# A change to a kernel

A Trainium2 kernel in raw Bass. Each change is traced through the code before it is run; then its result is given, and at the end why.

## The inputs

From the reference program:

~~~python
kernel_name = 'mk_early_fusion_d1_tok_img512_r4_4e34ba'
~~~

The reference program's inputs, by name, type and shape:

~~~text
x: float32 [8, 518, 518, 3]
txt: float32 [8, 77, 128]
L0_tok_conv_w: float32 [16, 16, 15, 128]
L0_tok_conv_b: float32 [128]
L0_tok_gamma: float32 [128]
L0_tok_beta: float32 [128]
L0_tok_dense_w: float32 [128, 128]
L0_tok_dense_b: float32 [128]
L0_attn_W_in: float32 [128, 1536]
L0_attn_b_in: float32 [1536]
L0_attn_W_out: float32 [512, 128]
L0_attn_b_out: float32 [128]
L0_ffn_pos_w: float32 [128, 1, 3]
L0_ffn_pos_b: float32 [128]
L0_ffn_qkv_w: float32 [384, 128]
L0_ffn_qkv_b: float32 [384]
L0_ffn_wo_w: float32 [128, 128]
L0_ffn_wo_b: float32 [128]
~~~

## The kernel

This version passes the check below. Parts that the changes do not touch are left out, as marked.

~~~python
from contextlib import ExitStack
import concourse.bass as bass
from concourse import mybir
B, IMG, CH = 8, 518, 3
P, D = 16, 128
G = (IMG - P) // P + 1
TXT = 77
L = G * G + TXT
NT = (L + 127) // 128
NPT = G * G // 128
LP = NT * 128
LAST = L - (NT - 1) * 128
U = P + 2
UV = U * CH
KU = 2 * UV
NK = U // 2
HA, DK = 8, 64
NP = HA // 2
HF, DF = 8, 16
TOK_EPS, EPS = 1e-3, 1e-5
NEG = -3.0e38
# ... lines 22 to 35 left out
def fill(name, c):
    n = FILLS.index(name)
    return n % 2, c * PER_CYCLE[n % 2] + n // 2
STEPS = 2 * NT
TILES = {2 + (NT - 1) * hh + max(i - 1, 0): [] for hh in range(2) for i in range(NT)}
for _hh in range(2):
    for _i in range(NT):
        TILES[2 + (NT - 1) * _hh + max(_i - 1, 0)].append(NT * _hh + _i)
NB = len(TILES)
HALF = 512
MAIN = 2 * HALF
TAIL = L - MAIN
def blocks(step):
# ... lines 49 to 103 stand in the diff
    ALU = mybir.AluOpType
    ACT = mybir.ActivationFunctionType
    AX = mybir.AxisListType
    ctx = ExitStack()
    with ctx:
        def sb(name, shape, dt=f32):
            return ctx.enter_context(nc.sbuf_tensor(name, shape, dt))
        def sem(name):
            return ctx.enter_context(nc.semaphore(name))
# ... lines 113 to 129 left out
        Wp = sb("Wp", [D, 3, 2, DK])
        O = sb("O", [128, NT, HA, DK])
        stack = sb("stack", [128, 2, HF, LP], bf16)
        qk = sb("qk", [128, 3, LP])
# ... lines 134 to 137 left out
        xT = sb("xT", [128, LP])
        xpT = sb("xpT", [128, LP])
# ... lines 140 to 146 stand in the diff
        st = sb("st", [128, NT, 6])
        mv = sb("mv", [128, NT, 2])
# ... lines 149 to 154 left out
        rinv = sb("rinv", [128, 2])
        top = sb("top", [128, 3, 16])
        negtop = sb("negtop", [128, 3])
# ... lines 158 to 170 left out
        logit_ps = ctx.enter_context(nc.psum_tensor("logit_ps", [128, 3 * HALF], f32))
        causal_ps = ctx.enter_context(nc.psum_tensor("causal_ps", [128, 4 * HALF], f32))
        out_ps = ctx.enter_context(nc.psum_tensor("out_ps", [128, HALF], f32))
        ring = [logit_ps, causal_ps]
        score_ps = causal_ps[:, 0:MAIN]
        turn_ps = [causal_ps[:, MAIN + HALF * i:MAIN + HALF * i + HALF] for i in (0, 1)]
        causal_sums = out_ps[:, 0:2 * DK]
        sparse_sums = out_ps[:, 2 * DK:2 * DK + NT * (DF + 1)].rearrange("p (t e) -> p t e", t=NT)
# ... lines 179 to 201 left out
        score_done = sem("score_done")
        score_free = sem("score_free")
        rowmax = sem("rowmax")
        turn_done = sem("turn_done")
        turn_free = sem("turn_free")
        sum_done = sem("sum_done")
        sum_free = sem("sum_free")
        causal_v = sem("causal_v")
# ... lines 210 to 214 left out
        logit_free = sem("logit_free")
        top8 = sem("top8")
# ... lines 217 to 223 stand in the diff
        frecip = sem("frecip")
        out2_done = sem("out2_done")
        out2_free = sem("out2_free")
        stored = sem("stored")
        held_v = sem("held_v")
        held_g = sem("held_g")
# ... lines 230 to 232 left out
            buf, n = fill(name, c)
            eng.wait_ge(ring_free[buf], n + 2)
# ... lines 235 to 243 stand in the diff
        conv_v = conv_w.rearrange("h w c d -> w c h d")
        FIRST_LOADS, ALL_LOADS = 17, 19
# ... lines 246 to 248 left out
        def _(sp):
# ... lines 250 to 265 left out
            for s, (du, dv) in enumerate(SHIFTS):
                for par in range(2):
                    ph0 = (par - du) % 2
                    t0 = (ph0 + du) // 2
                    for c in range(CH):
                        first = par * UV + dv * CH + c
# ... lines 272 to 300 left out
            def cycle(c, first, last):
# ... lines 302 to 315 left out
                for a, which in enumerate((Q_PARTS, K_PARTS)):
                    for r, s in enumerate(which):
                        sp.dma_start(stack[DF * r:DF * r + DF, a, :, :],
                                     scratch[a, s].rearrange("(h d) t -> d h t", h=HF)).then_inc(stacked, 16)
# ... lines 320 to 325 left out
            sp.wait_ge(stored, B * 32 + 16)
        @block.gpsimd
        def _(pool):
            nc.gpsimd.memset(stage[:, 0:5 * NK * D], 0.0).then_inc(zeroed, 1)
            nc.gpsimd.memset(ident[:, :], 0.0).then_inc(held_g, 1)
            nc.gpsimd.memset(mask_b[:, :], 0.0).then_inc(held_g, 1)
            nc.gpsimd.memset(X[0:32, 0, 0:UV], 0.0).then_inc(held_g, 1)
            nc.gpsimd.memset(H[:, NT - 1, :], 0.0).then_inc(h_free, 1)
            nc.gpsimd.memset(xpT[:, L:LP], 0.0).then_inc(held_g, 1)
            nc.gpsimd.memset(Vf[:, :, :, DF:DF + 1], 1.0).then_inc(held_g, 1)
            pool.wait_ge(held_g, 5)
            nc.gpsimd.affine_select(out=ident[:, :], in_=ident[:, :], compare_op=ALU.not_equal, fill=1.0,
                                    base=0, pattern=[[-1, 128]], channel_multiplier=1).then_inc(consts, 1)
            nc.gpsimd.affine_select(out=mask_b[:, :], in_=mask_b[:, :], compare_op=ALU.is_ge, fill=MASK,
                                    base=0, pattern=[[-1, 128]], channel_multiplier=1).then_inc(consts, 1)
            pool.wait_ge(consts, 2)
            nc.gpsimd.tensor_copy(ident_b[:, :], ident[:, :]).then_inc(consts, 1)
            pool.wait_ge(fold_loaded, 16 * 30)
            nc.gpsimd.tensor_tensor(Wf[0:KU], fold[0:KU, 0], fold[0:KU, 1], ALU.add).then_inc(setup_g, 1)
# ... lines 345 to 354 stand in the diff
                    for r in range(4):
# ... lines 356 to 372 stand in the diff
            return ring[buf], ring_done[buf]
        def chunks(start, width):
# ... lines 375 to 377 left out
        def _(pe):
            def transposes(dst, src_of, n, rows=128):
                for t in range(n):
                    last = nc.tensor.transpose(dst[0:rows, 128 * t:128 * t + 128], src_of(t), ident[:, :])
# ... lines 382 to 401 left out
            def tokens(c):
                for name in tok_order():
                    kind, i = name
                    acc, done = fill_wait(pe, name, c)
# ... lines 406 to 408 left out
                    elif kind == "Y":
# ... lines 410 to 413 left out
                        last.then_inc(done, 1)
                    elif kind == "ZT":
                        pe.wait_ge(z_ready, c + 1)
                        transposes(acc, lambda t: X1[:, t, :], NPT).then_inc(done, 1)
                    else:
# ... lines 419 to 422 left out
                        last.then_inc(done, 1)
                acc, done = fill_wait(pe, "X1T", c)
                pe.wait_ge(x1_ready, c + 1)
                transposes(acc, lambda t: X1[:, t, :], NT).then_inc(done, 1)
                wait_copied(pe, "X1T", c)
                pe.sem_inc(held_pe, 1)
            def turn(base, n, srcs, ptlen=None):
                pe.wait_ge(turn_free, base + (n + 1))
                bank = turn_ps[n % 2]
                for j, src in enumerate(srcs):
                    w = src.shape[-1]
                    last = nc.tensor.transpose(bank[0:w, 128 * j:128 * j + 128], src, ident[:, :])
# ... lines 435 to 464 stand in the diff
                        for c0, c1 in chunks(0, L):
                            last = nc.tensor.matmul(logit_ps[:, c0:c1], stack[:, 0, h, 128 * i:128 * i + 128],
                                                    stack[:, 1, h, c0:c1], start=True, stop=True)
                        last.then_inc(logit_done, 1)
                    elif event in ("proj_q", "proj_k"):
                        s = int(event == "proj_k")
                        if s == 0:
                            pe.wait_ge(wp_loaded, c * (NP * 48) + (p * 48 + 48))
                        pe.wait_ge(score_free, score_number(c, p, s) + 1)
                        w = Wp[:, s, :, :].rearrange("c h d -> c (h d)")
                        for c0, c1 in chunks(0, MAIN):
                            last = nc.tensor.matmul(score_ps[:, c0:c1], w, xT[:, c0:c1], start=True, stop=True)
                        last.then_inc(score_done, 1)
                    elif event == "proj_v":
                        pe.wait_ge(score_free, score_number(c, p, 2) + 1)
                        w = Wp[:, 2, :, :].rearrange("c h d -> c (h d)")
                        for t in range(NPT):
                            last = nc.tensor.matmul(score_ps[:, 128 * t:128 * t + 128],
# ... lines 483 to 489 stand in the diff
                            last = nc.tensor.matmul(turn_ps[g % 2][:, 128 * s:128 * s + 128], w, xT[:, MAIN:LP],
                                                    start=True, stop=True)
                        last.then_inc(turn_done, 1)
                        pe.wait_ge(turn_free, base + (g + 2))
                        w = Wp[:, 2, :, :].rearrange("c h d -> c (h d)")
                        nc.tensor.matmul(turn_ps[(g + 1) % 2][:, 0:128], xT[:, MAIN:LP], w, start=True, stop=True
                                         ).then_inc(turn_done, 1)
# ... lines 497 to 510 stand in the diff
                                nc.tensor.matmul(bank[:, 0:TAIL], ident_b[:, :], mask_b[:, 0:TAIL],
                                                 start=False, stop=True).then_inc(turn_done, 1)
                            width = min(128 * (i + 1), MAIN)
                            for c0, c1 in chunks(HALF * j, width):
                                diagonal = i < NT - 1 and c1 == HALF * j + width
                                last = nc.tensor.matmul(score_ps[:, c0:c1], q,
                                                        qk[rows, 1, c0 - HALF * j:c1 - HALF * j],
# ... lines 518 to 520 left out
                            if i < NT - 1:
                                d0 = HALF * j + 128 * i
# ... lines 523 to 558 stand in the diff
                pe.wait_ge(out2_free, (c - 1) * 2 + 2)
                for t in range(NT):
# ... lines 561 to 563 left out
            def projections(c, first):
                pe.wait_ge(sum_free, c * (NP * NB) + (NP * NB + 1))
                if not first:
                    pe.wait_ge(out2_free, (c - 1) * 2 + 3)
                for f in range(NT // 3):
                    acc, done = fill_wait(pe, ("OT", f), c)
                    transposes(acc, lambda t: Oflat[:, 128 * (12 * f + t):128 * (12 * f + t) + 128], 12
                               ).then_inc(done, 1)
                acc, done = fill_wait(pe, "RES", c)
# ... lines 573 to 579 left out
                last.then_inc(done, 1)
                acc, done = fill_wait(pe, "X2T", c)
                pe.wait_ge(x2_ready, c + 1)
                transposes(acc, lambda t: X1[:, t, :], NT).then_inc(done, 1)
                pe.wait_ge(pos_v, c * 3 + 3)
                for s, name in enumerate(("FQ", "FK")):
                    acc, done = fill_wait(pe, name, c)
                    for c0, c1 in chunks(0, LP):
                        last = nc.tensor.matmul(acc[:, c0:c1], WT[:, s, :], xpT[:, c0:c1], start=True, stop=True)
                    last.then_inc(done, 1)
                acc, done = fill_wait(pe, "FV", c)
# ... lines 591 to 593 left out
                last.then_inc(done, 1)
            def sparse_inputs(c):
# ... lines 596 to 618 stand in the diff
            def taken(name, c):
                buf, n = fill(name, c)
                act.wait_ge(ring_done[buf], n + 1)
                return ring[buf], ring_free[buf]
            def seed(c, k, n):
# ... lines 624 to 626 left out
                nc.scalar.activation(rstd[:, 0:n], rstd[:, 0:n], ACT.Exp, scale=-0.5).then_inc(seeded, 1)
            def tokens(c):
                for i in range(NPT):
                    acc, free = taken(("XT", i), c)
                    nc.scalar.copy(XT[0:KU, i % 2, 0:128 * NK], acc[0:KU, 0:128 * NK]).then_inc(free, 1)
                seed(c, 0, NPT)
                acc, free = taken(("ZT", 0), c)
                nc.scalar.copy(xT[:, 0:128 * NPT], acc[:, 0:128 * NPT]).then_inc(free, 1)
# ... lines 635 to 692 stand in the diff
                            nc.scalar.activation(PB[:, MAIN:L], tail[:, :], ACT.Exp, bias=negmax[:, s, 0:1],
                                                 scale=1.0, accum_out=rowsum[:, s, 1:2])
                        for j, t in enumerate(TILES[n]):
                            o, width = HALF * j, min(128 * (t % NT + 1), MAIN)
                            last = nc.scalar.activation(PB[:, o:o + width], score_ps[:, o:o + width], ACT.Exp,
# ... lines 698 to 726 stand in the diff
            def projections(c):
                for f in range(NT // 3):
                    acc, free = taken(("OT", f), c)
                    nc.scalar.copy(OTs[:, 1536 * f:1536 * f + 1536], acc[:, 0:1536]).then_inc(free, 1)
                seed(c, 2, NT)
                acc, free = taken("X2T", c)
                nc.scalar.copy(xT[:, :], acc[:, 0:LP]).then_inc(free, 1)
                for s, name in enumerate(("FQ", "FK")):
                    acc, free = taken(name, c)
                    scale = D ** -0.5 if s == 0 else 1.0
                    nc.scalar.activation(qkf[:, s, :], acc[:, 0:LP], ACT.Identity, bias=fqkv[:, s:s + 1],
                                         scale=scale)
                    nc.scalar.activation(parts[:, s, 0, :], acc[:, 0:LP], ACT.Identity, bias=fqkv[:, s:s + 1],
                                         scale=scale).then_inc(free, 1)
                acc, free = taken("FV", c)
# ... lines 742 to 762 stand in the diff
            def taken(name, c):
                buf, n = fill(name, c)
# ... lines 765 to 770 left out
            for q in range(NP):
# ... lines 772 to 774 left out
            nc.vector.tensor_scalar(gW[:, :], dW[:, :], cols[:, 0:1], None, ALU.mult).then_inc(setup_v, 1)
            nc.vector.tensor_scalar(bqkv[:, :, 0], bqkv[:, :, 0], DK ** -0.5, None, ALU.mult).then_inc(setup_v, 1)
            nc.vector.tensor_scalar(fqkv[:, 0:1], fqkv[:, 0:1], D ** -0.5, None, ALU.mult).then_inc(setup_v, 1)
# ... lines 778 to 787 left out
            def layernorm(src, dst, n, eps, c, k, ready):
                base = 7 * k
# ... lines 790 to 802 left out
                nc.vector.tensor_tensor(w, w, y, ALU.mult).then_inc(ln_v, 1)
                dve.wait_ge(ln_v, c * 21 + (base + 5))
                nc.vector.tensor_scalar(w, w, -0.5, 1.5, ALU.mult, ALU.add).then_inc(ln_v, 1)
                dve.wait_ge(ln_v, c * 21 + (base + 6))
                nc.vector.tensor_tensor(y, y, w, ALU.mult).then_inc(ln_v, 1)
                dve.wait_ge(ln_v, c * 21 + (base + 7))
# ... lines 809 to 812 left out
            def tokens(c):
# ... lines 814 to 825 left out
                dve.wait_ge(x1_ready, c + 1)
                nc.vector.tensor_tensor(H[:, :, :], H[:, :, :], X1[:, :, :], ALU.add).then_inc(res_v, 1)
# ... lines 828 to 837 stand in the diff
                def wait_step():
# ... lines 839 to 848 stand in the diff
                                                       ALU.min)
                    else:
                        for j, t in enumerate(TILES[n]):
                            o, width = HALF * j, 128 * (t % NT + 1)
                            last = nc.vector.reduce_max(negmax[:, s, j:j + 1], score_ps[:, o:o + width], AX.X,
# ... lines 854 to 875 stand in the diff
                        hold(dve, logit_done, T + 1, held_v)
# ... lines 877 to 903 stand in the diff
                dve.wait_ge(frecip, (c - 1) * HF + (h + 1))
                nc.vector.tensor_tensor(Oc[:, :, :].rearrange("p t (h d) -> p t h d", h=HF)[:, :, h, :],
                                        sparse_sums[:, :, 0:DF], rden[:, :].unsqueeze(2).broadcast_to((128, NT, DF)),
                                        ALU.mult).then_inc(head_free, 1)
            def output(c):
                normalise(c, HF - 1)
# ... lines 910 to 912 left out
                nc.vector.tensor_tensor(OUTB[:, :, :].rearrange("p t d -> p (t d)"), ring[1][:, 0:LP],
                                        H1[:, :, :].rearrange("p t d -> p (t d)"), ALU.add).then_inc(out2_free, 1)
            def projections(c):
# ... lines 916 to 927 left out
                nc.vector.scalar_tensor_tensor(xpT[:, 1:L], xT[:, 0:L - 1], cols[:, 2:3], xpT[:, 1:L],
                                               ALU.mult, ALU.add).then_inc(pos_v, 1)
                dve.wait_ge(pos_v, c * 3 + 2)
                nc.vector.scalar_tensor_tensor(xpT[:, 0:L - 1], xT[:, 1:L], cols[:, 4:5], xpT[:, 0:L - 1],
                                               ALU.mult, ALU.add).then_inc(pos_v, 1)
                for a, name in enumerate(("FQ", "FK")):
                    wait_copied(dve, name, c)
                    nc.vector.tensor_tensor(qkf[:, a, :], qkf[:, a, :], parts[:, a, 0, :], ALU.subtract
# ... lines 936 to 938 left out
                    dve.wait_ge(split_v, c * 6 + (3 * a + 2))
# ... lines 940 to 958 stand in the diff
        "L0_ffn_pos_b", "L0_ffn_qkv_w", "L0_ffn_qkv_b", "L0_ffn_wo_w", "L0_ffn_wo_b"]
def kernel(**inputs):
# ... lines 961 to 965 left out
    for name in _INS:
        a = np.ascontiguousarray(inputs[name])
        arrays[f"in_{name}"] = a
        args.append(nc.dram_tensor(f"in_{name}", a.shape, mybir.dt.from_np(a.dtype), kind="ExternalInput").ap())
    args.append(nc.dram_tensor("out_0", (B, L, D), mybir.dt.float32, kind="ExternalOutput").ap())
# ... lines 971 to 973 left out
~~~

## The check

Each version is built for the chip and then run in the instruction-level simulator with its race detector on. The run must end, and the outputs must be finite and agree with the reference within bounds. A version can fail by a data race, a semaphore race, a deadlock, NaN or inf, wrong values, a read of memory that it has not written, or a refusal by the build. The simulator fills memory that was never written with NaN and refuses most reads of bytes that still belong to an earlier tile.

## Change 1, to the kernel above

~~~diff
--- before.py
+++ after.py
@@ -49,55 +49,57 @@
     return [(t, k, HALF * j + 128 * k) for j, t in enumerate(TILES[step]) for k in range(t % NT + 1)]
 def fours(items):
     return [items[g:g + 4] for g in range(0, len(items), 4)]
-def round_events(sparse, causal, first):
-    ev = []
-    for n in range(STEPS):
-        if sparse:
-            ev.append(("logits", n))
-        if causal and n == 0:
-            ev.append(("proj_q", 0))
-        if causal and n == 1:
-            ev.append(("proj_v", 0))
-        if causal and n - 1 in TILES:
-            ev.append(("turn_causal", n - 1))
-        if causal and n in TILES:
-            ev.append(("scores", n))
-        if causal and n - 1 in TILES:
-            ev.append(("sum_causal", n - 1))
-        if sparse and (n >= 2 or not first):
-            ev.append(("weigh", n - 2))
-        if causal and n == 0:
-            ev.append(("proj_k", 0))
-        if causal and n == 1:
-            ev.append(("proj_last", 0))
-    if causal:
-        ev += [("turn_causal", STEPS - 1), ("sum_causal", STEPS - 1)]
-    return ev
-def count_groups(event, arg):
-    if event == "turn_causal":
-        return len(fours(blocks(arg)))
+WG = fours(range(NT))
+def step_events(n, sparse, causal, carried_sparse, carried_causal):
+    w = [("turn_sparse", n - 2, j) for j in range(len(WG))]
+    sw = [("sum_sparse", n - 2, j) for j in range(len(WG))]
+    if not (sparse if n >= 2 else carried_sparse):
+        w = sw = [None] * len(WG)
+    c, sc = [], []
+    if (causal and n - 1 in TILES) or (carried_causal and n == 0):
+        count = len(fours(blocks((n - 1) % STEPS)))
+        c = [("turn_causal", n - 1, j) for j in range(count)]
+        sc = [("sum_causal", n - 1, j) for j in range(count)]
+    c += [None] * (3 - len(c))
+    sc += [None] * (3 - len(sc))
+    ev = [("logits", n, 0) if sparse else None, w[0], w[1], sw[0], w[2], sw[1], c[0], sw[2],
+          ("proj_q", 0, 0) if causal and n == 0 else None,
+          ("proj_v", 0, 0) if causal and n == 1 else None,
+          ("exp_all", n, 0) if sparse else None,
+          ("scores", n, 0) if causal and n in TILES else None,
+          c[1], sc[0], c[2], sc[1], sc[2],
+          ("proj_k", 0, 0) if causal and n == 0 else None,
+          ("proj_last", 0, 0) if causal and n == 1 else None,
+          ("exp_causal", n, 0) if causal and n in TILES else None]
+    return [e for e in ev if e]
+def count_groups(event, n):
     if event == "scores":
-        return int(TILES[arg][0] % NT == NT - 1)
-    return {"weigh": len(fours(range(NT))), "proj_last": 2}.get(event, 0)
-def number_groups(sparse, causal, first):
-    at, n = {}, 0
-    for event, arg in round_events(sparse, causal, first):
-        at[event, arg] = n
-        n += count_groups(event, arg)
-    return at, n
-WEIGH = count_groups("weigh", 0)
-CAUSAL_GROUPS = number_groups(False, True, False)[1]
-SPARSE_GROUPS = number_groups(True, False, False)[1]
-assert CAUSAL_GROUPS % 2 == 0 and SPARSE_GROUPS % 2 == 0 and WEIGH * 2 % 2 == 0
-def groups_before(c, p, first):
-    per_round = CAUSAL_GROUPS + SPARSE_GROUPS
-    if isinstance(c, int) and c == 0:
-        return p * CAUSAL_GROUPS
-    own = SPARSE_GROUPS if isinstance(c, int) and c == B else per_round
-    done = NP * CAUSAL_GROUPS + (c - 1) * (NP * per_round)
-    return done if first else done + (p * own - 2 * WEIGH)
-def key_groups(n):
-    return [(g, min(g + 4, n)) for g in range(0, n, 4)]
+        return int(TILES[n][0] % NT == NT - 1)
+    return {"turn_causal": 1, "turn_sparse": 1, "proj_last": 2}.get(event, 0)
+def number_groups(start, steps, *kind):
+    at = {}
+    for n in range(steps):
+        for event in step_events(n, *kind):
+            at[event] = start
+            start += count_groups(*event[:2])
+    return at, start
+def round_groups(sparse, causal):
+    return (number_groups(0, STEPS, sparse, causal, False, False)[1],
+            number_groups(0, STEPS, sparse, causal, sparse, causal)[1])
+def groups_before(c, p):
+    own = round_groups(c != 0 if isinstance(c, int) else True, c != B if isinstance(c, int) else True)[1]
+    full, alone = round_groups(True, True)[1], round_groups(False, True)[1]
+    assert full % 2 == 0 and alone % 2 == 0 and own % 2 == 0
+    before = 0 if isinstance(c, int) and c == 0 else (c - 1) * (NP * full) + NP * alone
+    return before if isinstance(p, int) and p == 0 else before + (p - 1) * own
+def plan(c, p, sparse, causal, carried):
+    first = round_groups(sparse, causal)[0]
+    kind = (sparse, causal, sparse and carried, causal and carried)
+    steps = STEPS
+    if isinstance(p, int) and p == NP:
+        kind, steps = (False, False, sparse, causal), 2
+    at, _end = number_groups(first if carried else 0, steps, *kind)
+    return steps, kind, at, groups_before(c, p)
 def build(nc, x, txt, conv_w, conv_b, gamma, beta, dense_w, dense_b, W_in, b_in, W_out, b_out,
           pos_w, pos_b, qkv_w, qkv_b, wo_w, wo_b, out):
     f32, bf16 = mybir.dt.float32, mybir.dt.bfloat16
@@ -140,7 +142,6 @@
         Vf = sb("Vf", [128, NT, HF, DF + 1])
         A = sb("A", [128, 3, L])
         E1 = sb("E1", [128, 2, LP])
-        E2 = sb("E2", [128, L])
         PB = sb("PB", [128, LP])
         tail = sb("tail", [128, TAIL])
         PT = sb("PT", [128, 2, NT * 128])
@@ -217,7 +218,7 @@
         cut8 = sem("cut8")
         top16 = sem("top16")
         cut16 = sem("cut16")
-        rest = sem("rest")
+        marked = sem("marked")
         chosen = sem("chosen")
         weighed = sem("weighed")
         head_free = sem("head_free")
@@ -235,9 +236,13 @@
         def score_number(c, p, n):
             return c * (NP * (3 + NB)) + (p * (3 + NB) + n)
         def causal_step(c, p, step):
-            return c * (NP * NB) + (p * NB + (step - 2))
+            return c * (NP * NB) + (p * NB + (step - 2 if step >= 0 else step))
+        def step_scores(c, p, step):
+            return c * (NP * (3 + NB)) + (p * (3 + NB) + (step + 1 if step >= 0 else step))
         def sparse_tile(c, p, n):
             return (c - 1) * (HF * NT) + (p * STEPS + n)
+        def sums_read(m):
+            return m - 2 if m - 2 in TILES or m < 2 else -1
         def hold(eng, s, value, counter):
             eng.wait_ge(s, value)
             eng.sem_inc(counter, 1)
@@ -345,10 +350,10 @@
             for s in range(2, 5):
                 pool.wait_ge(setup_g, s - 1)
                 nc.gpsimd.tensor_tensor(Wf[0:KU], Wf[0:KU], fold[0:KU, s], ALU.add).then_inc(setup_g, 1)
-            pool.sem_inc(chosen, 1)
+            pool.sem_inc(chosen, 2)
             def halos(c):
                 if not (isinstance(c, int) and c == 0):
-                    hold(pool, chosen, (c - 1) * (HF * NT) + 1, held_g)
+                    hold(pool, chosen, (c - 1) * (HF * NT) + 2, held_g)
                 for i in range(NPT):
                     each = 96 if i == 0 else 64
                     hold(pool, x_loaded[i], c * each + each, held_g)
@@ -356,17 +361,21 @@
                         halo = X[32 * r:32 * r + 1, i, :].rearrange("p (u e) -> p u e", u=U)[:, 0:U, 0:CH]
                         last = nc.gpsimd.memset(halo, 0.0)
                     last.then_inc(x_ready, 1)
-            def differences(c):
+            def weights(c):
                 with pool.Fori(0, HF * NT // 6) as g:
                     for k in range(6):
-                        pool.wait_ge(rest, (c - 1) * (HF * NT) + (g * 6 + (k + 1)))
-                        nc.gpsimd.tensor_tensor(A[:, k % 3, :], E1[:, k % 2, 0:L], E2[:, :], ALU.subtract
+                        hold(pool, cut16, (c - 1) * (HF * NT) + (g * 6 + (k + 1)), held_g)
+                        nc.gpsimd.tensor_scalar(A[:, k % 3, :], A[:, k % 3, :], NEG, None, ALU.is_equal
+                                                ).then_inc(marked, 1)
+                        pool.wait_ge(logit_free, (c - 1) * (HF * NT) + (g * 6 + (k + 2)))
+                        hold(pool, marked, (c - 1) * (HF * NT) + (g * 6 + (k + 1)), held_g)
+                        nc.gpsimd.tensor_tensor(A[:, k % 3, :], A[:, k % 3, :], E1[:, k % 2, 0:L], ALU.mult
                                                 ).then_inc(chosen, 1)
             halos(0)
             with pool.Fori(1, B) as c:
                 halos(c)
-                differences(c)
-            differences(B)
+                weights(c)
+            weights(B)
         def fill_wait(pe, name, c):
             buf, n = fill(name, c)
             pe.wait_ge(ring_free[buf], n + 1)
@@ -435,30 +444,13 @@
                 last.then_inc(turn_done, 1)
             def copied(base, n):
                 pe.wait_ge(turn_free, base + (n + 3))
-            def weigh(c, p, n, base, g0):
-                i, h = n % NT, 2 * p + n // NT
-                pe.wait_ge(chosen, sparse_tile(c, p, n) + 2)
-                def group(j):
-                    turn(base, g0 + j, [A[:, n % 3, 128 * k:min(128 * k + 128, L)] for k in fours(range(NT))[j]])
-                def sums(j):
-                    copied(base, g0 + j)
-                    for k in fours(range(NT))[j]:
-                        rows = LAST if k == NT - 1 else 128
-                        last = nc.tensor.matmul(sparse_sums[:, i, :], PT[0:rows, 0, 128 * k:128 * k + 128],
-                                                Vf[0:rows, k, h, :], start=(k == 0), stop=(k == NT - 1))
-                    return last
-                group(0)
-                group(1)
-                if i == 0:
-                    pe.wait_ge(head_free, (c - 1) * HF + (2 * p + (n // NT + 1)))
-                sums(0)
-                group(2)
-                sums(1)
-                sums(2).then_inc(weighed, 1)
-            def a_round(c, p, sparse, causal, first):
-                at, _n = number_groups(sparse, causal, first)
-                base = groups_before(c, p, first)
-                for event, n in round_events(sparse, causal, first):
+            def a_round(c, p, sparse, causal, carried):
+                steps, kind, at, base = plan(c, p, sparse, causal, carried)
+                for m in range(steps):
+                    for key in step_events(m, *kind):
+                        tensor_event(c, p, m, key, sparse, causal, at, base)
+            def tensor_event(c, p, m, key, sparse, causal, at, base):
+                    event, n, j = key
                     if event == "logits":
                         pe.wait_ge(logit_free, sparse_tile(c, p, n) + 1)
                         h, i = 2 * p + n // NT, n % NT
@@ -483,7 +475,7 @@
                                                     xT[:, 128 * t:128 * t + 128], w, start=True, stop=True)
                         last.then_inc(score_done, 1)
                     elif event == "proj_last":
-                        g = at[event, n]
+                        g = at[key]
                         pe.wait_ge(turn_free, base + (g + 1))
                         for s in range(2):
                             w = Wp[:, s, :, :].rearrange("c h d -> c (h d)")
@@ -497,14 +489,14 @@
                     elif event == "scores":
                         order = n - 2
                         if order == 0:
-                            copied(base, at["proj_last", 0] + 1)
+                            copied(base, at["proj_last", 0, 0] + 1)
                         pe.wait_ge(score_free, score_number(c, p, 3 + order) + 1)
                         for j, t in enumerate(TILES[n]):
                             hh, i = divmod(t, NT)
                             rows = slice(DK * hh, DK * hh + DK)
                             q = qk[rows, 0, 128 * i:128 * i + 128]
                             if i == NT - 1:
-                                g = at[event, n]
+                                g = at[key]
                                 pe.wait_ge(turn_free, base + (g + 1))
                                 bank = turn_ps[g % 2]
                                 nc.tensor.matmul(bank[:, 0:TAIL], q, qk[rows, 1, MAIN:L], start=True, stop=False)
@@ -523,36 +515,43 @@
                                 last = nc.tensor.matmul(score_ps[:, d0:d0 + 128], ident_b[:, :], mask_b[:, :],
                                                         start=False, stop=True)
                         last.then_inc(score_done, 1)
+                    elif event == "turn_sparse":
+                        if j == 0:
+                            pe.wait_ge(chosen, sparse_tile(c, p, n) + 3)
+                        turn(base, at[key], [A[:, n % 3, 128 * k:min(128 * k + 128, L)] for k in WG[j]])
+                    elif event == "sum_sparse":
+                        i, h = n % NT, 2 * p + n // NT
+                        if j == 0 and causal:
+                            pe.wait_ge(sum_free, causal_step(c, p, sums_read(m)) + 2)
+                        if j == 0 and i == 0:
+                            pe.wait_ge(head_free, (c - 1) * HF + (2 * p + (n // NT + 1)))
+                        copied(base, at["turn_sparse", n, j])
+                        for k in WG[j]:
+                            rows = LAST if k == NT - 1 else 128
+                            last = nc.tensor.matmul(sparse_sums[:, i, :], PT[0:rows, 0, 128 * k:128 * k + 128],
+                                                    Vf[0:rows, k, h, :], start=(k == 0), stop=(k == NT - 1))
+                        if j == len(WG) - 1:
+                            last.then_inc(weighed, 1)
                     elif event == "turn_causal":
-                        pe.wait_ge(score_free, score_number(c, p, 3 + n - 2) + 2)
-                        for j, four in enumerate(fours(blocks(n))):
-                            turn(base, at[event, n] + j,
-                                 [PB[:, o:o + (LAST if k == NT - 1 else 128)] for _t, k, o in four])
+                        if j == 0:
+                            pe.wait_ge(score_free, step_scores(c, p, n) + 2)
+                        turn(base, at[key], [PB[:, o:o + (LAST if k == NT - 1 else 128)]
+                                             for _t, k, o in fours(blocks(n % STEPS))[j]])
                     elif event == "sum_causal":
-                        pe.wait_ge(sum_free, causal_step(c, p, n) + 1)
-                        if sparse and n == NT + 1:
-                            pe.wait_ge(head_free, (c - 1) * HF + (2 * p + 2))
-                        copied(base, at["turn_causal", n] + len(fours(blocks(n))) - 1)
-                        for q, (t, k, _o) in enumerate(blocks(n)):
+                        if j == 0:
+                            pe.wait_ge(sum_free, causal_step(c, p, n) + 1)
+                        copied(base, at["turn_causal", n, j])
+                        groups = fours(blocks(n % STEPS))
+                        for q, (t, k, _o) in enumerate(groups[j]):
                             hh, i = divmod(t, NT)
-                            j = TILES[n].index(t)
+                            o = DK * TILES[n % STEPS].index(t)
                             rows = LAST if k == NT - 1 else 128
-                            last = nc.tensor.matmul(causal_sums[:, DK * j:DK * j + DK],
-                                                    PT[0:rows, 1, 128 * q:128 * q + 128],
+                            last = nc.tensor.matmul(causal_sums[:, o:o + DK],
+                                                    PT[0:rows, 1, 512 * j + 128 * q:512 * j + 128 * q + 128],
                                                     Vp[0:rows, k, DK * hh:DK * hh + DK],
                                                     start=(k == 0), stop=(k == i))
-                        last.then_inc(sum_done, 1)
-                    else:
-                        if causal:
-                            before = n + 1 if n >= 1 else 1
-                            pe.wait_ge(sum_free, causal_step(c, p, before) + 2)
-                        weigh(c, p, n, base, at[event, n])
-            def sparse_tail(c, causal):
-                base = groups_before(c, NP, False)
-                if causal:
-                    pe.wait_ge(sum_free, c * (NP * NB) + (NP * NB + 1))
-                for j, n in enumerate((-2, -1)):
-                    weigh(c, NP, n, base, WEIGH * j)
+                        if j == len(groups) - 1:
+                            last.then_inc(sum_done, 1)
             def output(c):
                 pe.wait_ge(head_free, (c - 1) * HF + (HF + 1))
                 transposes(ring[0], lambda t: Oc[:, t, :], NT).then_inc(out2_done, 1)
@@ -596,23 +595,25 @@
                 pe.wait_ge(stacked, (c - 1) * 256 + 256)
                 wait_copied(pe, "FV", c - 1)
             tokens(0)
-            with pe.Fori(0, NP) as p:
-                a_round(0, p, False, True, False)
+            a_round(0, 0, False, True, False)
+            with pe.Fori(1, NP) as p:
+                a_round(0, p, False, True, True)
+            a_round(0, NP, False, True, True)
             projections(0, True)
             with pe.Fori(1, B) as c:
                 tokens(c)
                 sparse_inputs(c)
-                a_round(c, 0, True, True, True)
+                a_round(c, 0, True, True, False)
                 with pe.Fori(1, NP) as p:
-                    a_round(c, p, True, True, False)
-                sparse_tail(c, True)
+                    a_round(c, p, True, True, True)
+                a_round(c, NP, True, True, True)
                 output(c)
                 projections(c, False)
             sparse_inputs(B)
-            a_round(B, 0, True, False, True)
+            a_round(B, 0, True, False, False)
             with pe.Fori(1, NP) as p:
-                a_round(B, p, True, False, False)
-            sparse_tail(B, False)
+                a_round(B, p, True, False, True)
+            a_round(B, NP, True, False, True)
             output(B)
         @block.scalar
         def _(act):
@@ -635,58 +636,55 @@
                 seed(c, 1, NT)
                 acc, free = taken("X1T", c)
                 nc.scalar.copy(xT[:, :], acc[:, 0:LP]).then_inc(free, 1)
-            def copy_turned(slot, q0, n, last_rows=False):
-                full = n - last_rows
-                bank = copy_turned.bank
+            def copy_turned(bank, slot, q0, tiles):
+                short = tiles[-1] == NT - 1
+                full = len(tiles) - short
                 if full:
                     last = nc.scalar.copy(PT[:, slot, 128 * q0:128 * (q0 + full)], bank[:, 0:128 * full])
-                if last_rows:
+                if short:
                     o = 128 * (q0 + full)
                     last = nc.scalar.copy(PT[0:LAST, slot, o:o + 128], bank[0:LAST, 128 * full:128 * full + 128])
                 last.then_inc(turn_free, 1)
-            def a_round(c, p, sparse, causal, first):
-                at, _n = number_groups(sparse, causal, first)
-                base = groups_before(c, p, first)
+            def a_round(c, p, sparse, causal, carried):
+                steps, kind, at, base = plan(c, p, sparse, causal, carried)
                 def turned(g):
                     act.wait_ge(turn_done, base + (g + 1))
-                    copy_turned.bank = turn_ps[g % 2]
                     return turn_ps[g % 2]
                 def projected(s):
                     hold(act, score_done, score_number(c, p, s) + 1, held_a)
-                for n in range(STEPS):
-                    if causal and n == 0:
+                for key in [e for m in range(steps) for e in step_events(m, *kind)]:
+                    event, n, j = key
+                    if event == "turn_sparse":
+                        copy_turned(turned(at[key]), 0, 4 * j, WG[j])
+                    elif event == "turn_causal":
+                        copy_turned(turned(at[key]), 1, 4 * j, [k for _t, k, _o in fours(blocks(n % STEPS))[j]])
+                    elif event == "proj_q":
                         projected(0)
                         nc.scalar.activation(qk[:, 0, 0:MAIN], score_ps, ACT.Identity, bias=bqkv[:, p, 0:1],
                                              scale=DK ** -0.5).then_inc(score_free, 1)
-                    if causal and n == 1:
+                    elif event == "proj_v":
                         projected(2)
                         nc.scalar.copy(qk[:, 2, 0:MAIN], score_ps).then_inc(score_free, 1)
-                    if causal and ("scores", n) in at and count_groups("scores", n):
-                        bank = turned(at["scores", n])
-                        nc.scalar.copy(tail[:, :], bank[:, 0:TAIL]).then_inc(turn_free, 1)
-                    if sparse and (n >= 1 or not first):
-                        exp_rest(c, p, n - 1)
-                    if sparse and (n >= 2 or not first):
-                        for j, four in enumerate(fours(range(NT))):
-                            turned(at["weigh", n - 2] + j)
-                            copy_turned(0, four[0], len(four), four[-1] == NT - 1)
-                    if sparse:
-                        exp_all(c, p, n)
-                    if causal and n == 0:
+                    elif event == "proj_k":
                         projected(1)
                         nc.scalar.activation(qk[:, 1, 0:MAIN], score_ps, ACT.Identity, bias=bqkv[:, p, 1:2],
                                              scale=1.0).then_inc(score_free, 1)
-                    if causal and n == 1:
-                        g = at["proj_last", 0]
-                        bank = turned(g)
+                    elif event == "proj_last":
+                        bank = turned(at[key])
                         act.sem_inc(held_a, 1)
                         nc.scalar.activation(qk[:, 0, MAIN:LP], bank[:, 0:128], ACT.Identity,
                                              bias=bqkv[:, p, 0:1], scale=DK ** -0.5)
                         nc.scalar.activation(qk[:, 1, MAIN:LP], bank[:, 128:256], ACT.Identity,
                                              bias=bqkv[:, p, 1:2], scale=1.0).then_inc(turn_free, 1)
-                        bank = turned(g + 1)
-                        nc.scalar.copy(qk[:, 2, MAIN:LP], bank[:, 0:128]).then_inc(turn_free, 1)
-                    if causal and n in TILES:
+                        nc.scalar.copy(qk[:, 2, MAIN:LP], turned(at[key] + 1)[:, 0:128]).then_inc(turn_free, 1)
+                    elif event == "scores" and count_groups(event, n):
+                        nc.scalar.copy(tail[:, :], turned(at[key])[:, 0:TAIL]).then_inc(turn_free, 1)
+                    elif event == "exp_all":
+                        act.wait_ge(chosen, sparse_tile(c, p, n) + 1)
+                        act.wait_ge(cut8, sparse_tile(c, p, n) + 1)
+                        nc.scalar.activation(E1[:, n % 2, 0:L], logit_ps[:, 0:L], ACT.Exp,
+                                             bias=negtop[:, n % 3:n % 3 + 1], scale=1.0).then_inc(logit_free, 1)
+                    elif event == "exp_causal":
                         act.wait_ge(rowmax, causal_step(c, p, n) + 1)
                         s = n % 2
                         if TILES[n][0] % NT == NT - 1:
@@ -698,29 +696,6 @@
                                                         bias=negmax[:, s, j:j + 1], scale=1.0,
                                                         accum_out=rowsum[:, s, j:j + 1])
                         last.then_inc(score_free, 1)
-                        q0 = 0
-                        for j, four in enumerate(fours(blocks(n))):
-                            turned(at["turn_causal", n] + j)
-                            copy_turned(1, q0, len(four), four[-1][1] == NT - 1)
-                            q0 += 4
-            def exp_all(c, p, n):
-                act.wait_ge(cut8, sparse_tile(c, p, n) + 1)
-                nc.scalar.activation(E1[:, n % 2, 0:L], logit_ps[:, 0:L], ACT.Exp,
-                                     bias=negtop[:, n % 3:n % 3 + 1], scale=1.0).then_inc(logit_free, 1)
-            def exp_rest(c, p, n):
-                act.wait_ge(cut16, sparse_tile(c, p, n) + 1)
-                act.wait_ge(chosen, sparse_tile(c, p, n) + 1)
-                nc.scalar.activation(E2[:, :], A[:, n % 3, :], ACT.Exp, bias=negtop[:, n % 3:n % 3 + 1],
-                                     scale=1.0).then_inc(rest, 1)
-            def sparse_tail(c):
-                exp_rest(c, NP, -1)
-                base = groups_before(c, NP, False)
-                for m in range(2):
-                    for j, four in enumerate(fours(range(NT))):
-                        g = WEIGH * m + j
-                        act.wait_ge(turn_done, base + (g + 1))
-                        copy_turned.bank = turn_ps[g % 2]
-                        copy_turned(0, four[0], len(four), four[-1] == NT - 1)
             def output(c):
                 act.wait_ge(out2_done, (c - 1) * 2 + 1)
                 nc.scalar.copy(OcT[:, :], ring[0][:, 0:LP]).then_inc(out2_free, 1)
@@ -742,21 +717,23 @@
                 nc.scalar.copy(Vf[:, :, :, 0:DF], acc[:, 0:LP].rearrange("p (t h d) -> p t h d", t=NT, h=HF)
                                ).then_inc(free, 1)
             tokens(0)
-            with act.Fori(0, NP) as p:
-                a_round(0, p, False, True, False)
+            a_round(0, 0, False, True, False)
+            with act.Fori(1, NP) as p:
+                a_round(0, p, False, True, True)
+            a_round(0, NP, False, True, True)
             projections(0)
             with act.Fori(1, B) as c:
                 tokens(c)
-                a_round(c, 0, True, True, True)
+                a_round(c, 0, True, True, False)
                 with act.Fori(1, NP) as p:
-                    a_round(c, p, True, True, False)
-                sparse_tail(c)
+                    a_round(c, p, True, True, True)
+                a_round(c, NP, True, True, True)
                 output(c)
                 projections(c)
-            a_round(B, 0, True, False, True)
+            a_round(B, 0, True, False, False)
             with act.Fori(1, NP) as p:
-                a_round(B, p, True, False, False)
-            sparse_tail(B)
+                a_round(B, p, True, False, True)
+            a_round(B, NP, True, False, True)
             output(B)
         @block.vector
         def _(dve):
@@ -828,10 +805,11 @@
                 dve.wait_ge(res_v, c * 2 + 1)
                 nc.vector.tensor_tensor(H[:, :, :], H[:, :, :], bcast(boutB[:, :], NT), ALU.add).then_inc(res_v, 1)
             SMALL = 2 * 2 + NB + 2
-            def a_round(c, p, sparse, causal, first):
-                at, _n = number_groups(sparse, causal, first)
-                base = groups_before(c, p, first)
-                small = [0]
+            CARRIED = 3
+            def a_round(c, p, sparse, causal, carried):
+                steps, kind, at, base = plan(c, p, sparse, causal, carried)
+                sparse, causal = kind[0], kind[1]
+                small = [-CARRIED if kind[3] else 0]
                 def step(ins):
                     ins.then_inc(causal_v, 1)
                     small[0] += 1
@@ -839,10 +817,10 @@
                     dve.wait_ge(causal_v, c * (NP * SMALL) + (p * SMALL + small[0]))
                 def row_max(n):
                     s = n % 2
-                    dve.wait_ge(score_done, score_number(c, p, 3 + n - 2) + 1)
+                    dve.wait_ge(score_done, step_scores(c, p, n) + 1)
                     if TILES[n][0] % NT == NT - 1:
                         step(nc.vector.reduce_max(negparts[:, 0:1], score_ps, AX.X, negate=True))
-                        dve.wait_ge(turn_free, base + (at["scores", n] + 3))
+                        dve.wait_ge(turn_free, base + (at["scores", n, 0] + 3))
                         step(nc.vector.reduce_max(negparts[:, 1:2], tail[:, :], AX.X, negate=True))
                         wait_step()
                         last = nc.vector.tensor_tensor(negmax[:, s, 0:1], negparts[:, 0:1], negparts[:, 1:2],
@@ -854,22 +832,24 @@
                                                         negate=True)
                     last.then_inc(rowmax, 1)
                 def causal_out(n):
-                    s, k = n % 2, len(TILES[n])
-                    dve.wait_ge(score_free, score_number(c, p, 3 + n - 2) + 2)
-                    if TILES[n][0] % NT == NT - 1:
+                    s, tiles = n % 2, TILES[n % STEPS]
+                    k = len(tiles)
+                    dve.wait_ge(sum_done, causal_step(c, p, n) + 1)
+                    dve.wait_ge(score_free, step_scores(c, p, n) + 2)
+                    if tiles[0] % NT == NT - 1:
                         step(nc.vector.tensor_tensor(rowsum[:, s, 0:1], rowsum[:, s, 0:1], rowsum[:, s, 1:2],
                                                      ALU.add))
                         wait_step()
                     step(nc.vector.reciprocal(rinv[:, 0:k], rowsum[:, s, 0:k]))
                     wait_step()
-                    dve.wait_ge(sum_done, causal_step(c, p, n) + 1)
+                    pair = p if n >= 0 else p - 1
                     o_v = O[:, :, :, :].rearrange("p t (q e) d -> p t q e d", e=2)
-                    for j, t in enumerate(TILES[n]):
+                    for j, t in enumerate(tiles):
                         hh, i = divmod(t, NT)
-                        last = nc.vector.tensor_scalar(o_v[:, i, p, hh, :], causal_sums[:, DK * j:DK * j + DK],
+                        last = nc.vector.tensor_scalar(o_v[:, i, pair, hh, :], causal_sums[:, DK * j:DK * j + DK],
                                                        rinv[:, j:j + 1], None, ALU.mult)
                     last.then_inc(sum_free, 1)
-                for n in range(STEPS):
+                for n in range(steps):
                     s = n % 3
                     T = sparse_tile(c, p, n) if sparse else None
                     if sparse:
@@ -877,27 +857,24 @@
                         nc.vector.max(top[:, s, 0:8], logit_ps[:, 0:L]).then_inc(top8, 1)
                         dve.wait_ge(top8, T + 1)
                         nc.vector.tensor_scalar(negtop[:, s:s + 1], top[:, s, 0:1], -1.0, None, ALU.mult)
-                    if causal and n - 1 in TILES:
-                        causal_out(n - 1)
+                    if kind[3] if n < 2 else causal and n - 2 in TILES:
+                        causal_out(n - 2)
+                    if n == 2 and kind[2]:
+                        normalise(c, 2 * p - 1)
+                    if n == NT + 2 and sparse:
+                        normalise(c, 2 * p)
                     if sparse:
-                        if n >= 3 or not first:
+                        if n >= 3 or kind[2]:
                             hold(dve, weighed, T - 2, held_v)
                         nc.vector.match_replace(A[:, s, :], top[:, s, 0:8], logit_ps[:, 0:L], NEG
                                                 ).then_inc(cut8, 1)
+                        hold(dve, cut8, T + 1, held_v)
+                        nc.vector.max(top[:, s, 8:16], A[:, s, :]).then_inc(top16, 1)
                     if causal and n in TILES:
                         row_max(n)
                     if sparse:
-                        hold(dve, cut8, T + 1, held_v)
-                        nc.vector.max(top[:, s, 8:16], A[:, s, :]).then_inc(top16, 1)
-                        if n == 1 and not first:
-                            normalise(c, 2 * p - 1)
-                        if n == NT + 1:
-                            normalise(c, 2 * p)
                         hold(dve, top16, T + 1, held_v)
                         nc.vector.match_replace(A[:, s, :], top[:, s, 8:16], A[:, s, :], NEG).then_inc(cut16, 1)
-                if causal:
-                    causal_out(STEPS - 1)
-                    assert small[0] == SMALL
             def normalise(c, h):
                 dve.wait_ge(weighed, (c - 1) * (HF * NT) + (h * NT + NT))
                 nc.vector.reciprocal(rden[:, :], sparse_sums[:, :, DF]).then_inc(frecip, 1)
@@ -940,19 +917,23 @@
                     nc.vector.tensor_tensor(parts[:, a, 2, :], qkf[:, a, :], parts[:, a, 1, :], ALU.subtract
                                             ).then_inc(split_v, 1)
             tokens(0)
-            with dve.Fori(0, NP) as p:
-                a_round(0, p, False, True, False)
+            a_round(0, 0, False, True, False)
+            with dve.Fori(1, NP) as p:
+                a_round(0, p, False, True, True)
+            a_round(0, NP, False, True, True)
             projections(0)
             with dve.Fori(1, B) as c:
                 tokens(c)
-                a_round(c, 0, True, True, True)
+                a_round(c, 0, True, True, False)
                 with dve.Fori(1, NP) as p:
-                    a_round(c, p, True, True, False)
+                    a_round(c, p, True, True, True)
+                a_round(c, NP, True, True, True)
                 output(c)
                 projections(c)
-            a_round(B, 0, True, False, True)
+            a_round(B, 0, True, False, False)
             with dve.Fori(1, NP) as p:
-                a_round(B, p, True, False, False)
+                a_round(B, p, True, False, True)
+            a_round(B, NP, True, False, True)
             output(B)
 _INS = ["x", "txt", "L0_tok_conv_w", "L0_tok_conv_b", "L0_tok_gamma", "L0_tok_beta", "L0_tok_dense_w",
         "L0_tok_dense_b", "L0_attn_W_in", "L0_attn_b_in", "L0_attn_W_out", "L0_attn_b_out", "L0_ffn_pos_w",
~~~

### Trace

1. Hunks in order.
 - Event tables: `step_events`, `number_groups`, `plan` replace the round tables and renumber groups for `turn_ps[g % 2]`.
 - `E2` removed; semaphore `rest` becomes `marked`.
 - Helpers: `causal_step` takes negative steps; `step_scores` and `sums_read` are new.
 - Pool: `chosen` starts at 2; `weights` computes (A == NEG) * E1 into `A`.
 - PE: turns and sums are split by group, and `sparse_tail` becomes a round at p = NP. `sum_sparse` and `sum_causal` share bank `out_ps`.
 - ACT: `exp_rest` is gone and `exp_causal` closes a step.
 - DVE: `causal_out(n - 2)`, normalise at n == 2 and n == NT + 2, `small` from -3.
 - Drivers: round 0 of cycle 0 is peeled and NP rounds are added.

2. Constants: G = 32, L = 1101, NT = 9, STEPS = 18, LAST = TAIL = 77. TILES has keys 2..17, NB = 16; steps 2 and 10 hold two tiles. Causal groups for steps 2..9 are 1,1,1,2,2,2,2,3 = 14, and the same for 10..17. WG has three groups.

3. Do the group numbers close? Causal only: an uncarried round has 25 + 2 (`proj_last`) + 2 (`scores`) = 29, a carried one 32, the tail 3. 29 + 3*32 + 3 = 128 = 4*32, which is NP*alone. Full: 77 uncarried, 86 carried, tail 6 + 3 = 9; 77 + 258 + 9 = 344 = 4*86. Cycle B: 48, 54, 6; 48 + 162 + 6 = 216. For p = 1 the base is `before` and `at` starts at `first`, so it continues exactly. The odd 77 sits inside `at`; every base is even, so `at[key] % 2` is the true bank parity. PE and ACT walk the same `step_events` list.

4. Turn semaphores: group g waits `turn_free` base + g + 1 and `copied` waits g + 3, consistent with a start of 2. The tail wait `at["scores", n, 0] + 3` is the same form. `copy_turned` places group j at 512*j, and `sum_causal` reads `512 * j + 128 * q`. The last group [8] has full = 0, short = 1, so `last` is defined. Could ACT overwrite `PT` under an older sum? The new transpose follows that sum on PE, and the Trainium skill's TensorE page states that matmuls complete in program order; the copy waits `turn_done`. Closed.

5. Pool arithmetic. `chosen` is T + 3 after tile T, and `turn_sparse` waits sparse_tile + 3. E1 slot n % 2 was last read by T - 2; `exp_all` waits `chosen` T + 1, exactly that tile. `weights` waits `cut16` T + 1, then `logit_free` T + 2, which is `exp_all(T)` given the start of 1 implied by the PE wait T + 1. 72 tiles are 12 trips of 6, so k % 3 and k % 2 match n. The in-place mark is waited on by `marked` T + 1 before the multiply. Operands are SBUF, so GPSIMD may read them.

6. Is the value the same? Formerly E1 - exp(A - top): zero for unreplaced entries, E1 for replaced ones. The mark is 1 where A equals NEG, which both `match_replace` calls write. The product gives the same result. DVE reuses an A slot after `weighed` T - 2, which is the completed sum of T - 3.

7. `out_ps` bank, PE writing against DVE reading. `causal_out(n - 2)` starts after `sum_done` of step n - 2, finished at PE step n - 1. The next PE write is `sum_sparse` at m = n. `sums_read(4)` = 2 and the wait is causal_step + 2, which is that step's read finished. m = 0: -2 gives c*64 + 16p, reached when the previous round's step 16 is read. m = 1, 2, 3: -1 gives 16p + 1, the whole previous round. Without sparse work, `sum_causal` waits causal_step(m - 1) + 1, which is read m - 2. Closed for every m.

8. The removed wait `if sparse and n == NT + 1` protected normalise. Can a causal sum now hit `sparse_sums` while DVE reads? Normalise(2p) is at n = 11, after `causal_out(9)` has waited for PE's sums of m = 10. The next bank write is m = 11, tile 9, i = 0, which waits `head_free` 2p + 2. At n = 2, PE has no causal sum at m = 1 or m = 2 (steps 0 and 1 are not in TILES), and tile 0 waits `head_free` 2p + 1. The last head is normalised in `output`. No collision.

9. Accumulation flags: the three sparse groups of a tile end before `sc[0]` begins; only transposes and matmuls into other banks lie between. Causal groups also end within the step. No `start=True` clears an open group in `out_ps`, since within one step a tile's group is sequential.

10. Carried waits: step_scores(c, 1, -2) + 2 = 19 + 76c; with a start of 1, step 16 is score number 17 and leaves 19. Step -1 gives 20. `sum_done` for -2 needs 15 at p = 1, the fifteenth sum. Step indices: TILES[16] costs one `step`, TILES[17] costs two, hence CARRIED = 3; 4 + 16 + 2 = 22 = SMALL. `pair = p - 1` addresses the right heads of `O`. `Vp` is still the old pair's at m = 0, as `proj_v` comes at m = 1 after the carried sums.

11. Buffer reuse on ACT and DVE. `exp_causal(n)` overwrites `PB` after all copies of step n - 1's groups, each waiting for its transpose. `rowsum` and `negmax` slot n % 2: `causal_out(n - 2)` precedes `row_max(n)` on DVE and waits for the older exponent; ACT waits `rowmax`. `qk` is rewritten after the PE projection, which follows the old scores.

12. Is there a cycle? DVE at n waits `logit_done(n)` (first event of PE step n), sums and `weighed` from m = n - 1, then `scores(n)`. PE before `scores(n)` needs chosen(n - 2), which Pool raises from `cut16` and `logit_free` of that tile, and `causal_out(n - 2)`, normalise, and `exp_causal(n - 1)`: Pool's inputs and the other three are all earlier in DVE's or ACT's order. ACT's `exp_all(n)` needs cut8(n), before `row_max(n)`. ACT copies follow PE order. In the tail, n = 0 and 1 run both carried outputs with no logits wait. Halos of the next cycle come after `weights(c)`. No cycle.

13. Unseen lines: SP's waits on semaphores, and any dependence there on `chosen`, `rest` or `held_g`, are left out. `held_a` still rises by four per causal round.

14. Forecast: no fault found. The riskiest access is `normalise(c, 2 * p)` reading `out_ps` without the removed wait; it is closed by `causal_out(9)` before it and the `head_free` wait at i == 0 after it. Remaining doubt lies in the omitted lines.

Verdict before the run: it passes the check (chance of passing: 83 in 100).

### Result

The version passed the check.

## Why change 1 passed

A near version failed with a data race:

~~~text
RaceCondition: Single-core race (core 0)
WRITE(rinv) without proper synchronization with prior op READ(rinv) which is DVE instruction #91, but this WRITE is only synchronized with DVE instructions through #90.
Prior Instruction I-9482 : DVE TensorScalarPtr wait:S[sum_done]>=1 out=[dt.float32@O_set:[[4608, 128], [1, 64]]] in=[dt.float32@out_ps_set:[[512, 128], [1, 64]], dt.float32@rinv_set:[[2, 128], [1, 1]]] op0=AluOpType.mult reverse0=False op1=AluOpType.bypass reverse1=False apply_transpose=False is_tensor_scalar_addr=False is_scalar_tensor_tensor=False is_tensor_tensor_scan=False negate_second_output=False 
[cut]
~~~

From that version to this one (the hunks that bear on the fault; 4 others are left out):

~~~diff
--- before.py
+++ after.py
@@ -833,5 +835,6 @@
                     s, tiles = n % 2, TILES[n % STEPS]
                     k = len(tiles)
-                    dve.wait_ge(score_free, score_number(c, p, 3 + n - 2) + 2)
+                    dve.wait_ge(sum_done, causal_step(c, p, n) + 1)
+                    dve.wait_ge(score_free, step_scores(c, p, n) + 2)
                     if tiles[0] % NT == NT - 1:
                         step(nc.vector.tensor_tensor(rowsum[:, s, 0:1], rowsum[:, s, 0:1], rowsum[:, s, 1:2],
@@ -840,5 +843,4 @@
                     step(nc.vector.reciprocal(rinv[:, 0:k], rowsum[:, s, 0:k]))
                     wait_step()
-                    dve.wait_ge(sum_done, causal_step(c, p, n) + 1)
                     pair = p if n >= 0 else p - 1
                     o_v = O[:, :, :, :].rearrange("p t (q e) d -> p t q e d", e=2)
~~~

The fragile place is `rinv`, a single slot reused by every `causal_out`. `nc.vector.reciprocal(rinv[:, 0:k], rowsum[:, s, 0:k])` must follow the previous step's `tensor_scalar` reads.

In the passing version `dve.wait_ge(sum_done, causal_step(c, p, n) + 1)` stands before it. PE begins that sum only after `pe.wait_ge(sum_free, causal_step(c, p, n) + 1)`. For step 3 this is 2: the start of 1 plus the increment on step 2's last read. So `sum_done` reaches DVE only after the old reads.

The near version placed that wait after the reciprocal. Its message names a READ of `rinv` by a DVE `TensorScalarPtr` waiting on `sum_done` 1, the first read of step 2. The writer is not named; it is likely step 3's reciprocal.

The kernel before the change also waited late, yet held. `causal_out(n - 1)` waited for an exponent whose `rowmax` was issued after `causal_out(n - 2)`. With the output now two steps behind, that `rowmax` precedes the previous output's reads and does not cover them.

The rule, from the message, is that issue order on DVE does not order a write after an earlier read.

The trace in hindsight. The forecast was right. The decisive hazard was not examined: step 11 covers `PB`, `rowsum`, `negmax` and `qk` but not `rinv`. Step 7 uses the `sum_done` wait at the head of `causal_out`, but only for the `out_ps` bank; the same wait, through `sum_free`, protects `rinv`. Step 14 ranked `normalise` reading `out_ps` as riskiest, whereas the near run failed on `rinv`. The recounts agree: 128, 344 and 216 turn groups, `SMALL` 22, `sum_done` 15 at p = 1. Step 13 rests on left-out lines; the pass settles its doubts about them for the check, not for the chip.

To carry over. When a consumer is moved one step later in a software pipeline, recheck every single-slot scratch buffer it writes and reads on one engine: the semaphore chain that covered the old reads may now start before them.
